# A change to a kernel

A Trainium2 kernel in raw Bass. Each change is traced through the code before it is run; then its result is given, and at the end why.

## The inputs

From the reference program:

~~~python
kernel_name = 'mk_seq_postln_d1_jaxref_r8_859f54'
~~~

The reference program's inputs, by name, type and shape:

~~~text
L0_attn_x: float32 [1, 2048, 128]
L0_attn_Wqkv: float32 [1536, 128]
L0_attn_Wo: float32 [128, 512]
L0_ffn_ln_g: float32 [128]
L0_ffn_ln_b: float32 [128]
L0_ffn_aw1: float32 [128, 512]
L0_ffn_ab1: float32 [512]
L0_ffn_aw2: float32 [512, 128]
L0_ffn_ab2: float32 [128]
L0_ffn_gate_w: float32 [128, 6]
L0_ffn_gate_b: float32 [6]
L0_ffn_ew1: float32 [6, 128, 256]
L0_ffn_eb1: float32 [6, 256]
L0_ffn_ew2: float32 [6, 256, 128]
L0_ffn_eb2: float32 [6, 128]
L0_ffn_gens: float32 [4, 128, 128]
L0_ffn_gc_w: float32 [256, 1]
L0_ffn_gc_b: float32 [1]
~~~

## The kernel

This version passes the check below. Parts that the changes do not touch are left out, as marked.

~~~python
from contextlib import ExitStack
import concourse.bass as bass
from concourse import mybir
F32 = mybir.dt.float32
F32R = mybir.dt.float32r
BF16 = mybir.dt.bfloat16
I32 = mybir.dt.int32
ALU = mybir.AluOpType
ACT = mybir.ActivationFunctionType
AX = mybir.AxisListType
P = 128
T = 2048
E = 128
H = 8
D = 64
CH = 512
NC = T // CH
NT = T // P
TPC = CH // P
NEG = -1e30
LEAD = 22
PAIRS = [2 * (c + 1) for c in range(NC)]
PAIR0 = [sum(PAIRS[:c]) for c in range(NC + 1)]
NP = PAIR0[NC]
UNIT0 = [sum(TPC * (b + 1) for b in range(c)) for c in range(NC + 1)]
NU = UNIT0[NC]
EPS = 1e-5
NA = 4
NX = 6
NXB = 2
NB = NA + NX * NXB
N_SMALL = 9
N_VEC = 5 + NB
NROT = 4
SQUARINGS = 10
HALF = NROT // 2
EARLY = 5
CHOOSE = 12
CHOOSE_TANH = 9
LOGIT_BANK = (5, 7)
EARLY_FEATURES = 3
LAG = 3
RING = 4
NORM_STEPS = (3, 5, 5, 12)
LAYER1 = [P * j if j < NA else 2 * NA * P + P * (j - NA) for j in range(NB)]
LAYER2 = [NA * P + P * j if j < NA else 2 * NA * P + NX * NXB * P + P * (j - NA) for j in range(NB)]
W_COLS = 2 * NB * P
W_PARTS = 8
TURN_AT = {1: 5, 3: 6, 5: 7, 7: 8, 9: 9, 11: 10}
SQUARE_AT = {2: 5, 4: 6, 6: 7, 8: 8, 10: 9}
PRODUCT_AT = {12: 0, 13: 1, 14: 2}
FIRST_TANH_AT = 1
FIRST_WEIGHTS_AT = 3
FEATURES_AT = {0: 2, 2: 3}
LOW_AT = {1: 2, 3: 3}
LOGITS_AT, CHOOSE_AT = 4, 5
CHOOSE_STEPS = (5, 4, 0, 4)
WEIGHTS_AT = {10: 2, 12: 3}
WEIGHTS_LOW_AT = {11: 2, 13: 3}
T_ABEL, T_SPLIT, T_ROTATE, T_NONABEL, T_GATE, T_TANH, T_MIX, T_TURN, T_NORM = 1, 3, 5, 6, 7, 8, 9, 11, 12
def ln_steps(n):
    return 3 * n + 13
def chunk_of(starts, n):
    return max(c for c in range(NC) if starts[c] <= n)
def at(g, per, local):
    i, offset = g
    return i * (2 * per) + (offset * per + local)
def plus(g, n):
    return (g[0], g[1] + n)
def index(g):
    return g[0] * 2 + g[1]
def wait(eng, sem, value):
    if not isinstance(value, int) or value > 0:
        eng.wait_ge(sem, value)
PROJECT = {0: (0, 1), 6: (1, 1), 10: (2, 1), 16: (3, 1)}
OUTPUT = {5: (3, -1), 7: (0, 0), 12: (1, 0), 19: (2, 0)}
V_HIGH, V_LOW = 15, (16, 18)
DONE = {PAIR0[c + 1] + 2: (c, 0) for c in range(NC)}
def due(table, p, after, h):
    for slot, (c, ahead) in table.items():
        if (slot + after) % NP == p:
            of = h + ahead - (slot + after) // NP
            if 0 <= of < H:
                return [(c, of)]
    return []
def units(p, h):
    for n in (2 * p + LEAD, 2 * p + LEAD + 1):
        of, u = (h, n) if n < NU else (h + 1, n - NU)
        if 0 <= of < H:
            yield of, u
def unit_place(u):
    c = chunk_of(UNIT0, u)
    r, j = divmod(u - UNIT0[c], c + 1)
    return c, r, j, (CH if j < c else P * (r + 1))
def bank_in_turn(h, c):
    return (h * NC + c) % 2
def bank_beside(table, h, c):
    (slot, ahead), = [(s, a) for s, (of, a) in table.items() if of == c]
    pair = max((h - ahead) * NP + slot - 2, 0)
    return 1 - bank_in_turn(pair // NP, chunk_of(PAIR0, pair % NP))
def q_place(h, c):
    return (c + h % 2 if c == NC - 1 else c) * CH
def attention(nc, acc, ident, pos, qk, v_all, x, w_qkv, w_o, pe2, load_early):
    with ExitStack() as ctx:
        def sb(name, shape, dt=F32):
            return ctx.enter_context(nc.sbuf_tensor(name, shape, dt))
        def psum(name, shape, dt=F32):
            return ctx.enter_context(nc.psum_tensor(name, shape, dt))
        def sem(name):
            return ctx.enter_context(nc.semaphore(name))
        xh = sb("xh", [P, T], F32R)
        xl = sb("xl", [P, T], F32R)
        wth = sb("wth", [P, H, 2, D], F32R)
        wtl = sb("wtl", [P, H, 2, D], F32R)
        woh = sb("woh", [P, H, E], F32R)
        wol = sb("wol", [P, H, E], F32R)
        v1 = sb("v1", [P, 2, NT, 2 * D], F32R)
        v2 = sb("v2", [P, 2, NT, D], F32R)
        q1 = sb("q1", [P, T + CH], F32R)
        q2 = sb("q2", [P, T + CH], F32R)
        k1 = sb("k1", [P, 2, T], F32R)
        k2 = sb("k2", [P, 2, T], F32R)
        probs = sb("probs", [P, 2, 2, CH])
        probs_h = sb("probs_h", [P, 3, 2, CH], F32R)
        probs_l = sb("probs_l", [P, 2, 2, CH], F32R)
        oh = sb("oh", [P, 2, CH], F32R)
        l_rows = sb("l_rows", [P, 2, CH])
        scaled = sb("scaled", [P, CH])
        m_part = sb("m_part", [P, TPC, NC])
        m_max = sb("m_max", [P, 32])
        m_turn = sb("m_turn", [P, 32])
        l_inv = sb("l_inv", [P, CH // 32])
        ident_b = sb("ident_b", [P, P], BF16)
        mask_kq = sb("mask_kq", [P, 2 * P], BF16)
        wvh, wvl = k1[:, 1, 0:CH], k1[:, 1, CH:2 * CH]
        qk_hi, qk_lo = qk[:, 0, :], qk[:, 1, :]
        sums = slice(D, P)
        x_tok = probs[:].rearrange("p b j q -> p (b j q)").rearrange("p (n e) -> p n e", e=E)
        wq_raw = acc[:, 0:12 * P].rearrange("p (n e) -> p n e", n=12)
        wo_raw = v_all[:, 0, :, :].rearrange("p t d -> p (t d)").rearrange("p (h r d) -> p h r d", h=H, r=2)
        scores = psum("scores", [P, 2, 2, CH])
        max_ps = psum("max_ps", [P, 2, CH])
        out_ps = psum("out_ps", [P, 2, CH])
        def o_ps(h, c):
            return out_ps[:, bank_in_turn(h, c), :]
        def projected_ps(h, c):
            return out_ps[:, bank_beside(PROJECT, h, c), :]
        def output_ps(h, c):
            return out_ps[:, bank_beside(OUTPUT, h, c), :]
        names = """loaded_turned_0 loaded_turned_1 loaded_turned_2 loaded_turned_3 loaded_turned_4 loaded_turned_5
            loaded_turned_6 loaded_w_o loaded_positions identity_made masks_made ones_beside_v_made
            rows_beside_qk_made sum_cleared maxima_cleared setup_turned setup_high_ready setup_low_ready v_projected
            v_copied v_high_ready v_low_ready qk_projected qk_positioned qk_high_ready qk_low_ready
            max_operands_moved score_operands_moved max_scores_ready tile_max_ready row_max_ready row_max_turned
            max_row_moved scores_ready probs_ready probs_high_ready probs_low_ready pv_done
            head_out_high_ready head_out_low_ready sums_turned sums_inverted inverse_turned
            output_projected output_scaled output_added""".split()
        S = {n: sem(n) for n in names}
        block = ctx.enter_context(nc.Block())
        def group(n, hi):
            if n < 3:
                if n == 2:
                    return wvh if hi else wvl
                return (wth if hi else wtl)[:, 4 * n:4 * (n + 1), :, :].rearrange("p h s d -> p (h s d)")
            if n < 7:
                return (xh if hi else xl)[:, (n - 3) * CH:(n - 2) * CH]
            return (woh if hi else wol)[:, 4 * (n - 7):4 * (n - 6), :].rearrange("p h e -> p (h e)")
        def high(n):
            return group(n, True)
        GROUPS = 3 + 4 + 2
        @block.sync
        def _(sp):
            w_rows = w_qkv.rearrange("(h s d) e -> s d h e", h=H, s=3)
            for n in range(2):
                hs = slice(n * H // 2, (n + 1) * H // 2)
                for s in range(2):
                    sp.dma_start(wq_raw[s * D:(s + 1) * D, hs, :], w_rows[s][:, hs, :]).then_inc(S[f"loaded_turned_{n}"], 16)
            v_rows = w_rows[2].rearrange("d (n r) e -> r d n e", r=2)
            for r in range(2):
                sp.dma_start(wq_raw[r * D:(r + 1) * D, H:H + H // 2, :], v_rows[r]).then_inc(S["loaded_turned_2"], 16)
            x_rows = x.rearrange("b (n p) e -> p (b n) e", p=P)
            for c in range(NC):
                ts = slice(TPC * c, TPC * (c + 1))
                sp.dma_start(x_tok[:, ts, :], x_rows[:, ts, :]).then_inc(S[f"loaded_turned_{3 + c}"], 16)
            for r in range(2):
                sp.dma_start(wo_raw[:, :, r, :], w_o.rearrange("e (h d) -> e h d", d=D)).then_inc(S["loaded_w_o"], 16)
            sp.dma_start(pos[:], pe2).then_inc(S["loaded_positions"], 16)
            def move(out, src, signal):
                sp.dma_start(out.bitcast(F32), src.bitcast(F32)).then_inc(S[signal], 16)
            def section(h):
                for p in range(NP):
                    for c, of in due(PROJECT, p, 1, h):
                        ks = slice(c * CH, (c + 1) * CH)
                        qs = slice(q_place(of, c), q_place(of, c) + CH)
                        if of == 1 and c == 0:
                            sp.wait_ge(S["v_projected"], NT)
                        sp.wait_ge(S["qk_high_ready"], of * NC + c + 1)
                        move(k1[0:D, of % 2, ks], qk_hi[D:P, :], "max_operands_moved")
                        move(k1[D:P, of % 2, ks], qk_hi[D:P, :], "max_operands_moved")
                        if c < NC - 1:
                            wait(sp, S["scores_ready"], (of - 1) * NP + PAIR0[c + 1])
                        else:
                            wait(sp, S["scores_ready"], (of - 2) * NP + PAIR0[c + 1])
                        move(q1[0:D, qs], qk_hi[0:D, :], "max_operands_moved")
                        sp.wait_ge(S["qk_low_ready"], of * NC + c + 1)
                        move(q1[D:P, qs], qk_lo[0:D, :], "max_operands_moved")
                        move(q2[0:D, qs], qk_hi[0:D, :], "score_operands_moved")
                        move(k2[0:D, of % 2, ks], qk_lo[D:P, :], "score_operands_moved")
                    for of, u in units(p, h):
                        c = chunk_of(UNIT0, u)
                        if u + 1 == UNIT0[c + 1]:
                            sp.wait_ge(S["row_max_turned"], of * NC + c + 1)
                            row = q2[D:D + 1, q_place(of, c):q_place(of, c) + CH].rearrange("o (r a j) -> o r a j", r=TPC, a=TPC)
                            for a in range(TPC):
                                move(row[:, :, a, :], m_turn[32 * a:32 * a + TPC, :], "max_row_moved")
            sp.wait_ge(S["rows_beside_qk_made"], 3)
            for h in range(-1, H):
                section(h)
            sp.wait_ge(S["qk_positioned"], H * NC)
            sp.wait_ge(S["max_operands_moved"], 64 * H * NC)
            sp.wait_ge(S["score_operands_moved"], 32 * H * NC)
            sp.wait_ge(S["v_low_ready"], 2 * H)
            load_early(sp)
        @block.gpsimd
        def _(pool):
            pool.memset(ident[:], 0.0).then_inc(S["identity_made"], 1)
            pool.wait_ge(S["identity_made"], 1)
            pool.affine_select(out=ident[:], in_=ident[:], compare_op=ALU.not_equal, fill=1.0, base=0,
                               pattern=[[-1, P]], channel_multiplier=1).then_inc(S["identity_made"], 1)
            pool.memset(ident_b[:], 0.0).then_inc(S["masks_made"], 1)
            pool.memset(mask_kq[:], 0.0).then_inc(S["masks_made"], 1)
            pool.wait_ge(S["masks_made"], 2)
            pool.affine_select(out=ident_b[:], in_=ident_b[:], compare_op=ALU.not_equal, fill=1.0, base=0,
                               pattern=[[-1, P]], channel_multiplier=1).then_inc(S["masks_made"], 1)
            pool.affine_select(out=mask_kq[:], in_=mask_kq[:], compare_op=ALU.is_ge, fill=NEG, base=-P,
                               pattern=[[1, 2 * P]], channel_multiplier=-1).then_inc(S["masks_made"], 1)
            pool.wait_ge(S["masks_made"], 4)
            pool.memset(q2[D:P, :].bitcast(F32), 0.0).then_inc(S["rows_beside_qk_made"], 1)
            pool.memset(k2[D:P, :, :].bitcast(F32), 0.0).then_inc(S["rows_beside_qk_made"], 1)
            pool.wait_ge(S["rows_beside_qk_made"], 2)
            pool.memset(k2[D:D + 1, :, :].bitcast(F32), 1.0).then_inc(S["rows_beside_qk_made"], 1)
            pool.wait_ge(S["rows_beside_qk_made"], 3)
            for b in range(2):
                pool.memset(v1[:, b, :, D:2 * D].bitcast(F32), 1.0).then_inc(S["ones_beside_v_made"], 1)
            pool.wait_ge(S["setup_turned"], 3)
            pool.memset(acc[:], 0.0).then_inc(S["sum_cleared"], 1)
            pool.wait_ge(S["sum_cleared"], 1)
            def section(h):
                for p in range(NP):
                    if 0 <= h < H:
                        n = h * NP + p
                        c = chunk_of(PAIR0, p)
                        lo = CH // 2 if p == PAIR0[c + 1] - 1 else 0
                        wait(pool, S["probs_high_ready"], n + 1)
                        wait(pool, S["pv_done"], n - 1)
                        pool.tensor_tensor(probs_l[:, p % 2, :, lo:CH], probs[:, p % 2, :, lo:CH],
                                           probs_h[:, n % 3, :, lo:CH], ALU.subtract).then_inc(S["probs_low_ready"], 1)
                    for c, of in due(OUTPUT, p, 0, h):
                        qs = slice(c * CH, (c + 1) * CH)
                        pool.wait_ge(S["output_scaled"], of * NC + c + 1)
                        wait(pool, S["output_added"], of * NC + c)
                        pool.tensor_tensor(acc[:, qs], acc[:, qs], scaled[:], ALU.add).then_inc(S["output_added"], 1)
            for h in range(H + 1):
                section(h)
        @block.scalar
        def _(act):
            for n in range(GROUPS):
                act.wait_ge(S["setup_turned"], n + 1)
                act.activation(high(n), scores[:, n % 4 // 2, n % 2, :], ACT.Copy).then_inc(S["setup_high_ready"], 1)
            def section(h):
                for p in range(NP):
                    for c, of in due(DONE, p, 0, h):
                        act.wait_ge(S["pv_done"], of * NP + PAIR0[c + 1])
                        wait(act, S["output_projected"], of * NC + c - 1)
                        act.activation(oh[0:D, c % 2, :], o_ps(of, c)[0:D, :], ACT.Copy).then_inc(S["head_out_high_ready"], 1)
                    for c, of in due(PROJECT, p, 1, h):
                        n = of * NC + c
                        act.wait_ge(S["qk_positioned"], n + 1)
                        wait(act, S["max_operands_moved"], 64 * n)
                        wait(act, S["score_operands_moved"], 32 * n)
                        act.activation(qk_hi, projected_ps(of, c), ACT.Copy).then_inc(S["qk_high_ready"], 1)
                    if 0 <= h < H:
                        n = h * NP + p
                        c = chunk_of(PAIR0, p)
                        lo = CH // 2 if p == PAIR0[c + 1] - 1 else 0
                        act.wait_ge(S["scores_ready"], n + 1)
                        wait(act, S["probs_low_ready"], n - 1)
                        act.activation(probs[:, p % 2, :, lo:CH], scores[:, p % 2, :, lo:CH], ACT.Exp,
                                       scale=D ** -0.5).then_inc(S["probs_ready"], 1)
                        wait(act, S["pv_done"], n - 2)
                        act.activation(probs_h[:, n % 3, :, lo:CH], scores[:, p % 2, :, lo:CH], ACT.Exp,
                                       scale=D ** -0.5).then_inc(S["probs_high_ready"], 1)
                    if h < 0 and p < NT:
                        act.wait_ge(S["v_projected"], p + 1)
                        act.activation(v_all[:, :, p, :], scores[:, p % 4 // 2, p % 2, :].rearrange("p (h d) -> p h d", h=H),
                                       ACT.Copy).then_inc(S["v_copied"], 1)
                    if p == V_HIGH and 0 <= h + 1 < H:
                        wait(act, S["pv_done"], h * NP)
                        act.wait_ge(S["v_copied"], NT)
                        act.activation(v1[:, (h + 1) % 2, :, 0:D], v_all[:, h + 1, :, :], ACT.Copy).then_inc(S["v_high_ready"], 1)
            for h in range(-1, H + 1):
                section(h)
        @block.vector
        def _(dve):
            for n in range(GROUPS):
                dve.wait_ge(S["setup_high_ready"], n + 1)
                dve.tensor_tensor(group(n, False), scores[:, n % 4 // 2, n % 2, :], high(n), ALU.subtract).then_inc(S["setup_low_ready"], 1)
            dve.memset(m_max[:], 0.0).then_inc(S["maxima_cleared"], 1)
            dve.wait_ge(S["maxima_cleared"], 1)
            def section(h):
                for p in range(NP):
                    for c, of in due(DONE, p, 0, h):
                        n = of * NC + c
                        wait(dve, S["output_scaled"], n - 1)
                        dve.wait_ge(S["pv_done"], of * NP + PAIR0[c + 1])
                        dve.transpose(l_rows[sums, c % 2, :], o_ps(of, c)[sums, :]).then_inc(S["sums_turned"], 1)
                        dve.wait_ge(S["head_out_high_ready"], n + 1)
                        wait(dve, S["output_projected"], n - 1)
                        dve.tensor_tensor(oh[D:P, c % 2, :], o_ps(of, c)[0:D, :], oh[0:D, c % 2, :], ALU.subtract).then_inc(S["head_out_low_ready"], 1)
                    for c, of in due(PROJECT, p, 1, h):
                        n = of * NC + c
                        dve.wait_ge(S["qk_high_ready"], n + 1)
                        wait(dve, S["max_operands_moved"], 64 * n)
                        wait(dve, S["score_operands_moved"], 32 * n)
                        dve.tensor_tensor(qk_lo, projected_ps(of, c), qk_hi, ALU.subtract).then_inc(S["qk_low_ready"], 1)
                    for c, of in due(DONE, p, 1, h):
                        n = of * NC + c
                        dve.wait_ge(S["sums_turned"], n + 1)
                        wait(dve, S["inverse_turned"], n)
                        for rows in (slice(0, D), sums):
                            dve.reciprocal(l_inv[rows, :], l_rows[sums, c % 2, :].rearrange("p (b j) -> p b j", j=32)[:, :, 0]).then_inc(S["sums_inverted"], 1)
                        dve.wait_ge(S["sums_inverted"], 2 * (n + 1))
                        dve.transpose(l_rows[:, c % 2, :].rearrange("p (b j) -> p b j", j=32),
                                      l_inv[:].unsqueeze(2).to_broadcast([P, CH // 32, 32])).then_inc(S["inverse_turned"], 1)
                    for of, u in units(p, h):
                        c, r, j, width = unit_place(u)
                        if u == UNIT0[c]:
                            wait(dve, S["row_max_ready"], of * NC + c)
                        dve.wait_ge(S["max_scores_ready"], of * NU + u + 1)
                        dve.tensor_reduce(m_part[:, r, j:j + 1], max_ps[:, u % 2, 0:width], AX.X, ALU.max).then_inc(S["tile_max_ready"], 1)
                        if u + 1 == UNIT0[c + 1]:
                            n = of * NC + c
                            dve.wait_ge(S["tile_max_ready"], of * NU + u + 1)
                            wait(dve, S["row_max_turned"], n)
                            dve.tensor_reduce(m_max[:, 0:TPC], m_part[:, :, 0:c + 1], AX.X, ALU.max, negate=True).then_inc(S["row_max_ready"], 1)
                            dve.wait_ge(S["row_max_ready"], n + 1)
                            wait(dve, S["max_row_moved"], 64 * n)
                            dve.transpose(m_turn[:], m_max[:]).then_inc(S["row_max_turned"], 1)
                    for c, of in due(OUTPUT, p, 0, h):
                        n = of * NC + c
                        dve.wait_ge(S["output_projected"], n + 1)
                        dve.wait_ge(S["inverse_turned"], n + 1)
                        wait(dve, S["output_added"], n)
                        dve.tensor_tensor(scaled[:], output_ps(of, c), l_rows[:, c % 2, :], ALU.mult).then_inc(S["output_scaled"], 1)
                    for c, of in due(PROJECT, p, 0, h):
                        dve.wait_ge(S["qk_projected"], of * NC + c + 1)
                        dve.tensor_tensor(projected_ps(of, c), projected_ps(of, c), pos[:, c * CH:(c + 1) * CH], ALU.add).then_inc(S["qk_positioned"], 1)
                    if p in V_LOW and 0 <= h + 1 < H:
                        b, part = (h + 1) % 2, V_LOW.index(p)
                        ts = slice(part * NT // 2, (part + 1) * NT // 2)
                        dve.wait_ge(S["v_high_ready"], h + 2)
                        dve.tensor_tensor(v2[:, b, ts, :], v_all[:, h + 1, ts, :], v1[:, b, ts, 0:D], ALU.subtract).then_inc(S["v_low_ready"], 1)
# ... lines 363 to 366 left out
        def _(pe):
# ... lines 368 to 374 left out
                    pe.wait_ge(S["loaded_w_o"], 32)
                for j in range(4):
                    if n < 3:
                        src = wq_raw[:, 4 * n + j, :]
                    elif n < 7:
                        src = x_tok[:, 4 * (n - 3) + j, :]
                    else:
                        src = wo_raw[:, 4 * (n - 7) + j, :, :].rearrange("p r d -> p (r d)")
                    last = pe.transpose(scores[:, n % 4 // 2, n % 2, j * P:(j + 1) * P], src, ident[:])
                last.then_inc(S["setup_turned"], 1)
            def project_v(n):
                if n == 0:
                    pe.wait_ge(S["setup_low_ready"], GROUPS)
                if n >= 4:
                    pe.wait_ge(S["v_copied"], n - 3)
                ts = slice(n * P, (n + 1) * P)
                for k, (a, w) in enumerate(((xh, wvh), (xh, wvl), (xl, wvh))):
                    last = pe.matmul(scores[:, n % 4 // 2, n % 2, :], a[:, ts], w, start=(k == 0), stop=(k == 2))
                last.then_inc(S["v_projected"], 1)
            def project(h, c):
                xs = slice(c * CH, (c + 1) * CH)
                for k, (w, a) in enumerate(((wth, xh), (wth, xl), (wtl, xh))):
                    last = pe.matmul(projected_ps(h, c), w[:, h, :, :].rearrange("p s d -> p (s d)"), a[:, xs], start=(k == 0), stop=(k == 2))
                last.then_inc(S["qk_projected"], 1)
            def maximum(h, u):
                c, r, j, width = unit_place(u)
                if u == UNIT0[c]:
                    pe.wait_ge(S["max_operands_moved"], 64 * (h * NC + c + 1))
                wait(pe, S["tile_max_ready"], h * NU + u - 1)
                n = max(width, 2 * P)
                ks = slice(j * CH, j * CH + n)
                tile = q_place(h, c) + r * P
                last = pe.matmul(max_ps[:, u % 2, 0:n], q1[:, tile:tile + P], k1[:, h % 2, ks], start=True, stop=(j < c))
                if j == c:
                    last = pe.matmul(max_ps[:, u % 2, width - P:width], mask_kq[:, P:2 * P], ident_b[:], start=False, stop=True)
                last.then_inc(S["max_scores_ready"], 1)
            def output(h, c):
                pe.wait_ge(S["head_out_low_ready"], h * NC + c + 1)
                for part, w in enumerate((woh, wol)):
                    last = pe.matmul(output_ps(h, c), w[:, h, :], oh[:, c % 2, :], start=(part == 0), stop=(part == 1))
                last.then_inc(S["output_projected"], 1)
            def score_pair(h, p):
                c = chunk_of(PAIR0, p)
                b = h % 2
                if p == PAIR0[c]:
                    pe.wait_ge(S["max_row_moved"], 64 * (h * NC + c + 1))
                    pe.wait_ge(S["score_operands_moved"], 32 * (h * NC + c + 1))
                wait(pe, S["probs_high_ready"], h * NP + p - 1)
                for j in range(2):
                    kb = 2 * (p - PAIR0[c]) + j
                    diag = kb - TPC * c
                    lo = P * min(diag, 2) if diag > 0 else 0
                    ks = slice(kb * P, (kb + 1) * P)
                    qs = slice(q_place(h, c) + lo, q_place(h, c) + CH)
                    into = scores[:, p % 2, j, lo:CH]
                    pe.matmul(into, k1[:, b, ks], q1[:, qs], start=True, stop=False)
                    last = pe.matmul(into, k2[:, b, ks], q2[:, qs], start=False, stop=(diag < 0))
                    if diag >= 0:
                        m0 = 0 if diag == 3 else P
                        last = pe.matmul(scores[:, p % 2, j, (diag + 1) * P - (2 * P - m0):(diag + 1) * P], ident_b[:],
                                         mask_kq[:, m0:2 * P], start=False, stop=True)
                last.then_inc(S["scores_ready"], 1)
            held = {0: (), 1: ()}
            def take_bank(b, *released):
                for signal, value in held[b]:
                    pe.wait_ge(S[signal], value)
                held[b] = released
            def pv_pair(h, p):
                n = h * NP + p
                c = chunk_of(PAIR0, p)
                pe.wait_ge(S["probs_low_ready"], n + 1)
                if p == PAIR0[c]:
                    if p == 0:
                        pe.wait_ge(S["v_low_ready"], 2 * (h + 1))
# ... lines 449 to 461 left out
            def section(h):
                for p in range(NP):
                    if 0 <= h < H:
                        score_pair(h, p)
                    for of, u in units(p, h):
                        maximum(of, u)
                    for c, of in due(OUTPUT, p, 0, h):
                        take_bank(bank_beside(OUTPUT, of, c), ("output_scaled", of * NC + c + 1))
                        output(of, c)
                    for c, of in due(PROJECT, p, 0, h):
                        take_bank(bank_beside(PROJECT, of, c), ("qk_low_ready", of * NC + c + 1))
                        project(of, c)
                    if h < 0 and p < NT:
                        project_v(p)
                    if p >= 2 and 0 <= h < H:
                        pv_pair(h, p - 2)
                    if p < 2 and h > 0:
                        pv_pair(h - 1, NP - 2 + p)
# ... lines 480 to 485 left out
def layer_norm(dve, sem, base, src, dst, buf, n):
    stats, mean_var, s, pause = buf
    var, half, guess, t, bits = (s[:, i, 0:n] for i in range(5))
    if not isinstance(base, int) or base > 0:
        dve.wait_ge(sem, base)
    for i in range(n):
# ... lines 492 to 501 left out
    dve.tensor_scalar(var, mean_var[:, 0:n, 1], EPS, None, ALU.add).then_inc(sem, 1)
    yield
    base = base + 2 * n
    dve.wait_ge(sem, base + 1)
    dve.tensor_scalar(bits.bitcast(I32), var.bitcast(I32), 1, None, ALU.logical_shift_right).then_inc(sem, 1)
    yield
    dve.wait_ge(sem, base + 2)
    dve.tensor_scalar(guess.bitcast(I32), bits.bitcast(I32), -1, 0x5F3759DF, ALU.mult, ALU.add).then_inc(sem, 1)
    yield
    for k in range(3):
        dve.wait_ge(sem, base + 3 + 3 * k)
        dve.tensor_tensor(t, guess, guess, ALU.mult).then_inc(sem, 1)
        yield
        dve.wait_ge(sem, base + 4 + 3 * k)
        dve.scalar_tensor_tensor(half, var, -0.5, t, ALU.mult, ALU.mult).then_inc(sem, 1)
        yield
        dve.wait_ge(sem, base + 5 + 3 * k)
        dve.scalar_tensor_tensor(guess, half, 1.5, guess, ALU.add, ALU.mult).then_inc(sem, 1)
        yield
    dve.wait_ge(sem, base + 12)
    for i in range(n):
        dve.tensor_scalar(dst[:, i, :], src[:, i, :], mean_var[:, i, 0:1], guess[:, i:i + 1],
                          ALU.subtract, ALU.mult).then_inc(sem, 1)
        yield
class Early:
    def __init__(self, pos, qk, v_all, sems):
        self.x_in = pos[:].rearrange("p (n e) -> p n e", e=E)
        self.gens = qk[:, 0, :].bitcast(F32).rearrange("p (r j) -> p r j", r=NROT)
        small = qk[:, 1, :].bitcast(F32)
        self.vec_rows = small[0:N_VEC, 0:P]
        self.gw, self.gb, self.gcb = small[:, P:P + NX], small[:, P + NX:P + 2 * NX], small[:, P + 2 * NX:P + 2 * NX + 1]
        free = v_all[:].rearrange("p h t d -> p (h t d)")
        self.w_raw = free[:, 0:W_COLS]
        self.n2, self.y2 = (free[:, a:a + T].rearrange("p (n e) -> p n e", e=E) for a in (W_COLS, W_COLS + T))
        self.sems = sems
    def load(self, sp, x, ln_g, ln_b, aw1, ab1, aw2, ab2, gate_w, gate_b, ew1, eb1, ew2, eb2, gens, gc_w, gc_b):
        S = self.sems
        def row(a, n=1):
            return self.vec_rows[a:a + n, :]
        sp.dma_start(self.x_in, x.rearrange("b (n p) e -> p (b n) e", p=P)).then_inc(S["early_x_loaded"], 16)
        sp.dma_start(self.gens, gens.rearrange("r i j -> i r j")).then_inc(S["early_generators_loaded"], 16)
        small = [(self.gw, gate_w), (self.gb, gate_b.partition_broadcast(P)), (self.gcb, gc_b.partition_broadcast(P)),
                 (row(0), ln_g.rearrange("(o d) -> o d", o=1)), (row(1), ln_b.rearrange("(o d) -> o d", o=1)),
                 (row(2), ab2.rearrange("(o d) -> o d", o=1)), (row(3, 2), gc_w.rearrange("(o d) u -> o (d u)", o=2)),
                 (row(5, NA), ab1.rearrange("(m p) -> m p", p=P)),
                 (row(5 + NA, NX * NXB), eb1.rearrange("e (k p) -> (e k) p", p=P))]
        assert len(small) == N_SMALL
        for dst, src in small:
            sp.dma_start(dst, src).then_inc(S["early_small_loaded"], 16)
        A, X = NA * P, NX * NXB * P
        sp.dma_start(self.w_raw[:, 0:A], aw1).then_inc(S["early_weights_loaded"], 16)
        sp.dma_start(self.w_raw[:, A:2 * A].rearrange("p (m d) -> p m d", m=NA), aw2.rearrange("(m p) d -> p m d", p=P)).then_inc(S["early_weights_loaded"], 16)
        sp.dma_start(self.w_raw[:, 2 * A:2 * A + X].rearrange("p (e h) -> p e h", e=NX), ew1.rearrange("e d h -> d e h")).then_inc(S["early_weights_loaded"], 16)
        sp.dma_start(self.w_raw[:, 2 * A + X:].rearrange("p (e k d) -> p e k d", e=NX, k=NXB),
                     ew2.rearrange("e (k p) d -> p e k d", p=P)).then_inc(S["early_weights_loaded"], 16)
def feed_forward(nc, early, acc, ident, eb2, out):
    with ExitStack() as ctx:
        def sb(name, shape, dt=F32):
            return ctx.enter_context(nc.sbuf_tensor(name, shape, dt))
        def sem(name):
            return ctx.enter_context(nc.semaphore(name))
        w_hi = sb("w_hi", [P, W_COLS], F32R)
        w_lo = sb("w_lo", [P, W_COLS], F32R)
        x_in, gens_sb, vec_rows, w_raw = early.x_in, early.gens, early.vec_rows, early.w_raw
        n2, y2 = early.n2, early.y2
        gw, gb, gcb = early.gw, early.gb, early.gcb
# ... lines 568 to 573 left out
        xn_lo = sb("xn_lo", [P, T], F32R)
        gen = sb("gen", [P, NROT, P])
        gen_t = sb("gen_t", [P, NROT, P])
        gen2_t = sb("gen2_t", [P, NROT, P])
        series = sb("series", [P, NROT, P])
        e_sum = sb("e_sum", [P, NROT, P])
        e_turn = sb("e_turn", [P, NROT, P])
        e_last = sb("e_last", [P, P])
        half_eye = sb("half_eye", [P, P])
# ... lines 583 to 596 left out
        before = sb("before", [P, NX, NX])
# ... lines 598 to 618 left out
        ps = ctx.enter_context(nc.psum_tensor("ps_ffn", [P, 8, CH], F32))
# ... lines 620 to 631 left out
        S = {n: sem("ffn_" + n) for n in names}
# ... lines 633 to 652 left out
        PART = W_COLS // W_PARTS
        @block.gpsimd
        def _(pool):
# ... lines 656 to 659 left out
            pool.wait_ge(S["generator_scaled"], 2)
            pool.tensor_tensor(series[:], series[:], half_eye[:].unsqueeze(1).to_broadcast([P, NROT, P]), ALU.add).then_inc(S["series_steps"], 1)
            for h in range(2):
                hs = half(h)
# ... lines 664 to 676 left out
            def section(c, first=False):
                for j in range(NB):
                    if first and j + 1 == min(PRODUCT_AT):
                        pool.wait_ge(S["squared_exponential_taken"], 2 * SQUARINGS)
                        pool.tensor_tensor(e_last[:], e_sum[:, NROT - 1, :], ident[:], ALU.add).then_inc(S["last_exponential_ready"], 1)
                    if j < NA:
                        pool.wait_ge(S["dense_high_ready"], c * NA + (j + 1))
                    else:
                        pool.wait_ge(S["hidden_high_ready"], c * (NB - NA) + (j - NA + 1))
                    wait(pool, S["second_layer_done"], c * NB + (j - RING + 1))
                    r = j % RING
                    pool.tensor_tensor(hid_lo[:, r, :], hid[:, r, :], hid_hi[:, r, :], ALU.subtract).then_inc(S["hidden_low_ready"], 1)
# ... lines 689 to 752 left out
            def section(c, cur, prev, first=False, second=False):
                for j in range(NB):
                    if cur:
                        bias = ab1_col[:, j:j + 1] if j < NA else eb1_col[:, j - NA:j - NA + 1]
                        act.wait_ge(S["hidden_scores_ready"], c * NB + (j + 1))
                        wait(act, S["hidden_low_ready"], c * NB + (j - RING + 1))
                        act.activation(hid[:, j % RING, :], ps[:, j % 2, :], ACT.Gelu, bias=bias).then_inc(S["hidden_ready"], 1)
                        if j > NA:
                            high(c, j - 1)
                    if first and j == FIRST_TANH_AT:
                        gap_tanh(0)
                    if first and j == FIRST_WEIGHTS_AT:
                        for n in range(2):
                            weights_high(n)
                    if second and j in FEATURES_AT:
                        to_features(FEATURES_AT[j])
                    if second and j == CHOOSE_AT + 2:
                        gap_tanh(1)
                    if second and j in WEIGHTS_AT:
                        weights_high(WEIGHTS_AT[j])
                    if first and j in TURN_AT:
                        turned(TURN_AT[j])
                    if first and j in SQUARE_AT:
                        squared(SQUARE_AT[j])
                    if first and j in PRODUCT_AT:
                        k = PRODUCT_AT[j]
                        act.wait_ge(S["rotation_multiplied"], k + 1)
                        if k < HALF:
                            act.activation(rot[:, k, :], product(0)[:, 0, :], ACT.Copy).then_inc(S["rotation_taken"], 1)
                        else:
                            act.activation(rot_hi[:], product(0)[:, 0, :], ACT.Copy).then_inc(S["rotation_high_ready"], 1)
                    if prev and j == T_ABEL:
                        act.wait_ge(S["second_layer_done"], (c - 1) * NB + NA)
                        wait(act, S["mix_steps"], (c - 1) * 3)
                        act.activation(abel[:], ps[:, 4, :], ACT.Identity, bias=ab2_col).then_inc(S["abel_ready"], 1)
                    if prev and j == T_SPLIT:
                        act.wait_ge(S["moe_summed"], c)
                        wait(act, S["moe_rotated"], c - 1)
                        act.activation(moe_hi[:], ps[:, 5, :], ACT.Copy).then_inc(S["moe_high_ready"], 1)
                    if prev and j == T_NONABEL:
                        act.wait_ge(S["moe_rotated"], c)
                        wait(act, S["gate_summed"], c - 1)
                        wait(act, S["mix_steps"], (c - 1) * 3)
                        act.activation(nonabel[:], ps[:, 6, :], ACT.Copy).then_inc(S["nonabel_ready"], 1)
                    if prev and j == T_TANH:
                        act.wait_ge(S["gate_summed"], c)
                        wait(act, S["mix_steps"], (c - 1) * 3)
                        act.activation(ps[:, 7, :], ps[:, 7, :], ACT.Tanh, scale=0.5, bias=gcb_half[:]).then_inc(S["gate_tanh_ready"], 1)
                if cur:
                    high(c, NB - 1)
# ... lines 803 to 902 left out
            def section(c, cur, prev, first=False, second=False):
                rest, choice = norms(1), choose(1)
                for j in range(NB):
                    if second and j in LOW_AT:
                        input_low(LOW_AT[j])
                    if second and j == CHOOSE_AT:
                        add_gate_bias(1)
                    if second and 0 <= j - CHOOSE_AT < len(CHOOSE_STEPS):
                        for _ in range(CHOOSE_STEPS[j - CHOOSE_AT]):
                            next(choice, None)
                    if second and j in WEIGHTS_LOW_AT:
                        weights_low(WEIGHTS_LOW_AT[j])
                    if first and j == max(PRODUCT_AT) + 1:
                        dve.wait_ge(S["rotation_high_ready"], 1)
                        dve.tensor_tensor(rot_lo[:], product(0)[:, 0, :], rot_hi[:], ALU.subtract).then_inc(S["rotation_low_ready"], 1)
                    for _ in range(5 if first else 0):
                        next(rest, None)
                    if cur and j < NA:
                        r = j % RING
                        dve.wait_ge(S["hidden_ready"], c * NB + (j + 1))
                        wait(dve, S["second_layer_done"], c * NB + (j - RING + 1))
                        dve.tensor_copy(hid_hi[:, r, :], hid[:, r, :]).then_inc(S["dense_high_ready"], 1)
                    if first and j == FIRST_TANH_AT:
                        for _ in first_choice:
                            pass
                    if first and j == FIRST_WEIGHTS_AT:
                        for n in range(2):
                            weights_low(n)
                    if cur and j >= NA:
                        n = j - NA
                        dve.wait_ge(S["hidden_ready"], c * NB + (j + 1))
                        dve.wait_ge(S["expert_weight_spread"], c * NX + (n // NXB + 1))
                        dve.tensor_tensor(hid[:, j % RING, :], hid[:, j % RING, :], ps[:, 2 + n // NXB % 2, :], ALU.mult).then_inc(S["hidden_weighted"], 1)
                    if prev and j == T_SPLIT:
                        dve.wait_ge(S["moe_high_ready"], c)
                        dve.tensor_tensor(moe_lo[:], ps[:, 5, :], moe_hi[:], ALU.subtract).then_inc(S["moe_low_ready"], 1)
                    if prev and j == T_MIX:
                        base = (c - 1) * 3
                        dve.wait_ge(S["nonabel_ready"], c)
                        dve.wait_ge(S["abel_ready"], c)
                        wait(dve, S["mix_steps"], base)
                        dve.tensor_tensor(delta[:], ps[:, 6, :], abel[:], ALU.subtract).then_inc(S["mix_steps"], 1)
                        dve.wait_ge(S["gate_tanh_ready"], c)
                        dve.wait_ge(S["mix_steps"], base + 1)
                        dve.scalar_tensor_tensor(ps[:, 7, :], ps[:, 7, :], 1.0, delta[:], ALU.add, ALU.mult).then_inc(S["mix_steps"], 1)
                        dve.wait_ge(S["mix_steps"], base + 2)
                        wait(dve, S["mixed_turned"], c - 1)
                        dve.scalar_tensor_tensor(mixed[:], ps[:, 7, :], 0.5, abel[:], ALU.mult, ALU.add).then_inc(S["mix_steps"], 1)
                    if prev and j == T_NORM:
                        dve.wait_ge(S["mixed_turned"], c)
                        ts = bass.ds((c - 1) * TPC, TPC)
                        wait(dve, S["last_norm_steps"], ln_steps(TPC) * (c - 1))
                        dve.scalar_tensor_tensor(last_sum[:], y1[:, ts, :], 2.0, ps[:, 6, :].rearrange("p (t e) -> p t e", e=E),
                                                 ALU.mult, ALU.add).then_inc(S["second_residual_ready"], 1)
                        dve.wait_ge(S["second_residual_ready"], c)
                        norm = layer_norm(dve, S["last_norm_steps"], ln_steps(TPC) * (c - 1), last_sum[:], y2[:, ts, :], ln_buf, TPC)
                    if prev and j >= T_NORM:
                        for _ in range(NORM_STEPS[j - T_NORM]):
                            next(norm)
# ... lines 962 to 967 left out
        def _(pe):
# ... lines 969 to 1063 left out
            def section(c, cur, prev, first=False, second=False):
                for j in range(NB):
# ... lines 1066 to 1096 left out
                    if first and j in PRODUCT_AT:
# ... lines 1098 to 1101 left out
                        else:
                            pe.wait_ge(S["rotation_taken"], k)
                        pe.matmul(product(0)[:, 0, :], e_turn[:, NROT - 2 - k, :], rot[:, k - 1, :] if k else e_last[:],
                                  start=True, stop=True).then_inc(S["rotation_multiplied"], 1)
                    if prev and j < LAG:
# ... lines 1107 to 1125 left out
                    if prev and j == T_TURN:
                        pe.wait_ge(S["mix_steps"], 3 * c)
                        for t in range(TPC):
                            last = pe.transpose(ps[:, 6, t * P:(t + 1) * P], mixed[:, t * P:(t + 1) * P], ident[:])
                        last.then_inc(S["mixed_turned"], 1)
            pe.wait_ge(S["residual_ready"], NC)
            pe.wait_ge(S["features_low_ready"], 2)
            pe.wait_ge(S["weights_low_ready"], LAYER2[NA] // PART)
            pe.wait_ge(S["features_ready"], 4)
            pe.wait_ge(S["pick_made"], 1)
            pe.wait_ge(S["weights_cleared"], 1)
            section(0, True, False, first=True)
            section(1, True, True, second=True)
            pe.wait_ge(S["expert_weights_low_ready"], 1 + NC)
            pe.wait_ge(S["features_low_ready"], NC)
            with pe.Fori(2, NC) as c:
                section(c, True, True)
            section(NC, False, True)
def transformer_block(nc, x, w_qkv, w_o, ln_g, ln_b, aw1, ab1, aw2, ab2, gate_w, gate_b, ew1, eb1, ew2, eb2,
                      gens, gc_w, gc_b, pe2, out):
    ffn_arrays = (x, ln_g, ln_b, aw1, ab1, aw2, ab2, gate_w, gate_b, ew1, eb1, ew2, eb2, gens, gc_w, gc_b)
    with ExitStack() as ctx:
        def sb(name, shape, dt=F32):
            return ctx.enter_context(nc.sbuf_tensor(name, shape, dt))
        acc = sb("acc", [P, T])
        ident = sb("ident", [P, P])
        pos = sb("pos", [P, T])
        qk = sb("qk", [P, 2, CH], F32R)
        v_all = sb("v_all", [P, H, NT, D])
        loaded = {name: ctx.enter_context(nc.semaphore(name)) for name in ("early_x_loaded", "early_generators_loaded",
                                                                     "early_small_loaded", "early_weights_loaded")}
        early = Early(pos, qk, v_all, loaded)
        attention(nc, acc, ident, pos, qk, v_all, x, w_qkv, w_o, pe2, lambda sp: early.load(sp, *ffn_arrays))
        feed_forward(nc, early, acc, ident, eb2, out)
_INS = ["L0_attn_x", "L0_attn_Wqkv", "L0_attn_Wo", "L0_ffn_ln_g", "L0_ffn_ln_b", "L0_ffn_aw1", "L0_ffn_ab1",
        "L0_ffn_aw2", "L0_ffn_ab2", "L0_ffn_gate_w", "L0_ffn_gate_b", "L0_ffn_ew1", "L0_ffn_eb1", "L0_ffn_ew2",
        "L0_ffn_eb2", "L0_ffn_gens", "L0_ffn_gc_w", "L0_ffn_gc_b"]
def position_table():
    import numpy as np
    pos = np.arange(T, dtype=np.float32)[:, None]
    div = np.exp(np.arange(0, D, 2, dtype=np.float32) * np.float32(-np.log(10000.0) / D))
    angle = pos * div
    table = np.stack([np.sin(angle), np.cos(angle)], axis=-1).reshape(T, D).astype(np.float32)
    return np.ascontiguousarray(np.concatenate([table.T, table.T], axis=0))
def kernel(**inputs):
    import concourse.bacc as bacc
    import numpy as np
    from concourse.bass_utils import run_bass_kernel_spmd
    nc = bacc.Bacc("TRN2", target_bir_lowering=False, num_devices=1)
    arrays = {name: np.ascontiguousarray(inputs[name]) for name in _INS}
    arrays["positions"] = position_table()
    args = [nc.dram_tensor(name, a.shape, F32, kind="ExternalInput").ap() for name, a in arrays.items()]
    args.append(nc.dram_tensor("out", (1, T, E), F32, kind="ExternalOutput").ap())
    transformer_block(nc, *args)
    result = run_bass_kernel_spmd(nc, [arrays], core_ids=[0])
    return result.results[0]["out"]
~~~

## The check

Each version is built for the chip and then run in the instruction-level simulator with its race detector on. The run must end, and the outputs must be finite and agree with the reference within bounds. A version can fail by a data race, a semaphore race, a deadlock, NaN or inf, wrong values, a read of memory that it has not written, or a refusal by the build. The simulator fills memory that was never written with NaN and refuses most reads of bytes that still belong to an earlier tile.

## Change 1, to the kernel above

~~~diff
--- before.py
+++ after.py
@@ -73,6 +73,7 @@
     if not isinstance(value, int) or value > 0:
         eng.wait_ge(sem, value)
 PROJECT = {0: (0, 1), 6: (1, 1), 10: (2, 1), 16: (3, 1)}
+FIRST_PROJECT = {0: (0, 1), 4: (1, 1), 8: (2, 1), 13: (3, 1)}
 OUTPUT = {5: (3, -1), 7: (0, 0), 12: (1, 0), 19: (2, 0)}
 V_HIGH, V_LOW = 15, (16, 18)
 DONE = {PAIR0[c + 1] + 2: (c, 0) for c in range(NC)}
@@ -80,8 +81,10 @@
     for slot, (c, ahead) in table.items():
         if (slot + after) % NP == p:
             of = h + ahead - (slot + after) // NP
-            if 0 <= of < H:
+            if 0 <= of < H and not (table is PROJECT and of == 0):
                 return [(c, of)]
+    if table is PROJECT and h < 0:
+        return due(FIRST_PROJECT, p, after, h)
     return []
 def units(p, h):
     for n in (2 * p + LEAD, 2 * p + LEAD + 1):
@@ -100,6 +103,10 @@
     return 1 - bank_in_turn(pair // NP, chunk_of(PAIR0, pair % NP))
 def q_place(h, c):
     return (c + h % 2 if c == NC - 1 else c) * CH
+def stage(qk, n):
+    return qk[:, n % 2, 0, :], qk[:, n % 2, 1, :]
+def moves(n, per):
+    return 16 * per * (n // 2 + 1)
 def attention(nc, acc, ident, pos, qk, v_all, x, w_qkv, w_o, pe2, load_early):
     with ExitStack() as ctx:
         def sb(name, shape, dt=F32):
@@ -133,7 +140,6 @@
         ident_b = sb("ident_b", [P, P], BF16)
         mask_kq = sb("mask_kq", [P, 2 * P], BF16)
         wvh, wvl = k1[:, 1, 0:CH], k1[:, 1, CH:2 * CH]
-        qk_hi, qk_lo = qk[:, 0, :], qk[:, 1, :]
         sums = slice(D, P)
         x_tok = probs[:].rearrange("p b j q -> p (b j q)").rearrange("p (n e) -> p n e", e=E)
         wq_raw = acc[:, 0:12 * P].rearrange("p (n e) -> p n e", n=12)
@@ -151,7 +157,7 @@
             loaded_turned_6 loaded_w_o loaded_positions identity_made masks_made ones_beside_v_made
             rows_beside_qk_made sum_cleared maxima_cleared setup_turned setup_high_ready setup_low_ready v_projected
             v_copied v_high_ready v_low_ready qk_projected qk_positioned qk_high_ready qk_low_ready
-            max_operands_moved score_operands_moved max_scores_ready tile_max_ready row_max_ready row_max_turned
+            max_operands_moved_0 max_operands_moved_1 score_operands_moved_0 score_operands_moved_1 max_scores_ready tile_max_ready row_max_ready row_max_turned
             max_row_moved scores_ready probs_ready probs_high_ready probs_low_ready pv_done
             head_out_high_ready head_out_low_ready sums_turned sums_inverted inverse_turned
             output_projected output_scaled output_added""".split()
@@ -192,20 +198,23 @@
                     for c, of in due(PROJECT, p, 1, h):
                         ks = slice(c * CH, (c + 1) * CH)
                         qs = slice(q_place(of, c), q_place(of, c) + CH)
+                        n = of * NC + c
+                        qk_hi, qk_lo = stage(qk, n)
+                        max_moved, score_moved = f"max_operands_moved_{n % 2}", f"score_operands_moved_{n % 2}"
                         if of == 1 and c == 0:
                             sp.wait_ge(S["v_projected"], NT)
                         sp.wait_ge(S["qk_high_ready"], of * NC + c + 1)
-                        move(k1[0:D, of % 2, ks], qk_hi[D:P, :], "max_operands_moved")
-                        move(k1[D:P, of % 2, ks], qk_hi[D:P, :], "max_operands_moved")
+                        move(k1[0:D, of % 2, ks], qk_hi[D:P, :], max_moved)
+                        move(k1[D:P, of % 2, ks], qk_hi[D:P, :], max_moved)
                         if c < NC - 1:
                             wait(sp, S["scores_ready"], (of - 1) * NP + PAIR0[c + 1])
                         else:
                             wait(sp, S["scores_ready"], (of - 2) * NP + PAIR0[c + 1])
-                        move(q1[0:D, qs], qk_hi[0:D, :], "max_operands_moved")
+                        move(q1[0:D, qs], qk_hi[0:D, :], max_moved)
                         sp.wait_ge(S["qk_low_ready"], of * NC + c + 1)
-                        move(q1[D:P, qs], qk_lo[0:D, :], "max_operands_moved")
-                        move(q2[0:D, qs], qk_hi[0:D, :], "score_operands_moved")
-                        move(k2[0:D, of % 2, ks], qk_lo[D:P, :], "score_operands_moved")
+                        move(q1[D:P, qs], qk_lo[0:D, :], max_moved)
+                        move(q2[0:D, qs], qk_hi[0:D, :], score_moved)
+                        move(k2[0:D, of % 2, ks], qk_lo[D:P, :], score_moved)
                     for of, u in units(p, h):
                         c = chunk_of(UNIT0, u)
                         if u + 1 == UNIT0[c + 1]:
@@ -217,8 +226,9 @@
             for h in range(-1, H):
                 section(h)
             sp.wait_ge(S["qk_positioned"], H * NC)
-            sp.wait_ge(S["max_operands_moved"], 64 * H * NC)
-            sp.wait_ge(S["score_operands_moved"], 32 * H * NC)
+            for n in range(H * NC - 2, H * NC):
+                sp.wait_ge(S[f"max_operands_moved_{n % 2}"], moves(n, 4))
+                sp.wait_ge(S[f"score_operands_moved_{n % 2}"], moves(n, 2))
             sp.wait_ge(S["v_low_ready"], 2 * H)
             load_early(sp)
         @block.gpsimd
@@ -275,9 +285,11 @@
                         act.activation(oh[0:D, c % 2, :], o_ps(of, c)[0:D, :], ACT.Copy).then_inc(S["head_out_high_ready"], 1)
                     for c, of in due(PROJECT, p, 1, h):
                         n = of * NC + c
+                        qk_hi, _ = stage(qk, n)
                         act.wait_ge(S["qk_positioned"], n + 1)
-                        wait(act, S["max_operands_moved"], 64 * n)
-                        wait(act, S["score_operands_moved"], 32 * n)
+                        if n >= 2:
+                            act.wait_ge(S[f"max_operands_moved_{n % 2}"], moves(n - 2, 4))
+                            act.wait_ge(S[f"score_operands_moved_{n % 2}"], moves(n - 2, 2))
                         act.activation(qk_hi, projected_ps(of, c), ACT.Copy).then_inc(S["qk_high_ready"], 1)
                     if 0 <= h < H:
                         n = h * NP + p
@@ -319,9 +331,11 @@
                         dve.tensor_tensor(oh[D:P, c % 2, :], o_ps(of, c)[0:D, :], oh[0:D, c % 2, :], ALU.subtract).then_inc(S["head_out_low_ready"], 1)
                     for c, of in due(PROJECT, p, 1, h):
                         n = of * NC + c
+                        qk_hi, qk_lo = stage(qk, n)
                         dve.wait_ge(S["qk_high_ready"], n + 1)
-                        wait(dve, S["max_operands_moved"], 64 * n)
-                        wait(dve, S["score_operands_moved"], 32 * n)
+                        if n >= 2:
+                            dve.wait_ge(S[f"max_operands_moved_{n % 2}"], moves(n - 2, 4))
+                            dve.wait_ge(S[f"score_operands_moved_{n % 2}"], moves(n - 2, 2))
                         dve.tensor_tensor(qk_lo, projected_ps(of, c), qk_hi, ALU.subtract).then_inc(S["qk_low_ready"], 1)
                     for c, of in due(DONE, p, 1, h):
                         n = of * NC + c
@@ -399,7 +413,8 @@
             def maximum(h, u):
                 c, r, j, width = unit_place(u)
                 if u == UNIT0[c]:
-                    pe.wait_ge(S["max_operands_moved"], 64 * (h * NC + c + 1))
+                    n = h * NC + c
+                    pe.wait_ge(S[f"max_operands_moved_{n % 2}"], moves(n, 4))
                 wait(pe, S["tile_max_ready"], h * NU + u - 1)
                 n = max(width, 2 * P)
                 ks = slice(j * CH, j * CH + n)
@@ -418,7 +433,8 @@
                 b = h % 2
                 if p == PAIR0[c]:
                     pe.wait_ge(S["max_row_moved"], 64 * (h * NC + c + 1))
-                    pe.wait_ge(S["score_operands_moved"], 32 * (h * NC + c + 1))
+                    n = h * NC + c
+                    pe.wait_ge(S[f"score_operands_moved_{n % 2}"], moves(n, 2))
                 wait(pe, S["probs_high_ready"], h * NP + p - 1)
                 for j in range(2):
                     kb = 2 * (p - PAIR0[c]) + j
@@ -526,8 +542,8 @@
 class Early:
     def __init__(self, pos, qk, v_all, sems):
         self.x_in = pos[:].rearrange("p (n e) -> p n e", e=E)
-        self.gens = qk[:, 0, :].bitcast(F32).rearrange("p (r j) -> p r j", r=NROT)
-        small = qk[:, 1, :].bitcast(F32)
+        self.gens = qk[:, 0, 0, :].bitcast(F32).rearrange("p (r j) -> p r j", r=NROT)
+        small = qk[:, 0, 1, :].bitcast(F32)
         self.vec_rows = small[0:N_VEC, 0:P]
         self.gw, self.gb, self.gcb = small[:, P:P + NX], small[:, P + NX:P + 2 * NX], small[:, P + 2 * NX:P + 2 * NX + 1]
         free = v_all[:].rearrange("p h t d -> p (h t d)")
@@ -1150,7 +1166,7 @@
         acc = sb("acc", [P, T])
         ident = sb("ident", [P, P])
         pos = sb("pos", [P, T])
-        qk = sb("qk", [P, 2, CH], F32R)
+        qk = sb("qk", [P, 2, 2, CH], F32R)
         v_all = sb("v_all", [P, H, NT, D])
         loaded = {name: ctx.enter_context(nc.semaphore(name)) for name in ("early_x_loaded", "early_generators_loaded",
                                                                      "early_small_loaded", "early_weights_loaded")}
~~~

### Trace

1. Hunks in order.
   - `FIRST_PROJECT` gives new slots 0, 4, 8, 13 for head 0.
   - `due` skips `of == 0` in PROJECT and falls to FIRST_PROJECT when `h < 0`.
   - `stage`/`moves` are added: two copies of qk, and a parity count of moved bytes.
   - `qk_hi, qk_lo` globals are dropped.
   - Two semaphores become four, by parity of n = of*4 + c.
   - SP moves, SP final waits, ACT and DVE write guards, `maximum` and `score_pair` waits are rewritten.
   - `Early` views and the shape of `qk` change to [P, 2, 2, CH].

2. Constants: PAIR0 = 0, 2, 6, 12, 20; NP = 20; UNIT0 = 0, 4, 12, 24, 40; NU = 40. In section -1, `units` gives head 0's u = 0, 1 at p = 9 (2*9+22 = 40), chunk 1 from p = 11, chunk 2 from p = 15, and chunk 3 (u = 24) at section 0, p = 1.

3. `due`, by hand. At h = -1, PROJECT gives of = 0 at each slot and is refused, so the loop falls through to FIRST_PROJECT, where `table is PROJECT` is false and of = -1+1 = 0 is returned. After-0 events land at p = 0, 4, 8, 13; after-1 events at 1, 5, 9, 14. None wraps. At h = 0, PROJECT gives of = 1 at 0, 6, 10, 16 as earlier; the fallback needs `h < 0`. OUTPUT and DONE never match `table is PROJECT`. Each of the 32 values of n occurs once, on every engine alike.

4. Do the earlier slots meet their consumers? `maximum(0, 0)` at p = 9 needs n = 0, moved at p = 1. Chunk 1 at p = 11 needs n = 1 from p = 5; chunk 2 at p = 15 needs n = 2 from p = 9; chunk 3 needs n = 3 from p = 14. All precede in program order.

5. Deadlock question in section -1. PE p = 4: `take_bank` waits qk_low_ready 1, from DVE p = 1, which needs ACT p = 1 and DVE's position add at p = 0. PE p = 8 waits 2 (DVE p = 5). PE p = 13 first issues u = 8, 9, then waits 3 (DVE p = 9, where qk_low stands ahead of the units loop). DVE p = 13 reduces u = 8, 9 and then waits qk_projected 4, matching PE's order. ACT p = 9 waits moves(0), issued by SP at p = 1; ACT p = 14 waits moves(1), from SP p = 5. SP p = 10 waits row_max_turned 1, produced by DVE p = 10 from u = 3. SP p = 14 moves n = 3 before it waits row_max_turned 2. Every edge points backward, so there is no cycle here.

6. Bank for those projections: `bank_beside(PROJECT, 0, c)` still uses PROJECT's slots, max(-20+slot-2, 0) = 0, so bank 1 for all four c. The table mismatch is harmless: in section -1 no pv, OUTPUT or DONE touches out_ps, and each project waits the previous qk_low_ready. That wait also covers ACT's read, since DVE waits qk_high_ready. Head 1 chunk 0, in section 0 p = 0, gets bank 1 as well and waits qk_low_ready 4.

7. Can stage n%2 be overwritten while moves of n still read it? ACT at n >= 2 waits `moves(n - 2, 4)` and `moves(n - 2, 2)`. For n = 2: 64 and 32 on parity 0, exactly four and two DMAs at 16. For n = 3: the same on parity 1. For n = 31: moves(29, 4) = 16*4*15 = 960, fifteen odd values times 64. DVE repeats both waits before writing qk_lo. DVE's earlier read of qk_hi(n-2) is also finished, because the q1[D:P] move was issued only after qk_low_ready n-1. The slot is safe.

8. Semaphore question: with n and n+1 in flight together, could the increments of one fill the count of the other? They are on different semaphores. The pair n and n+2 share one, but SP issues n+2's first move after qk_high_ready n+3, which ACT raises only after both counts for n are full. The Trainium skill's DMA page warns that two in-flight DMAs on one semaphore make intermediate values meaningless; here only the total of a whole n is awaited, and n+2 cannot start before it. Closed by ACT's two guarded waits.

9. The old count for n implied every earlier n; the parity count adds up only the moves of the same parity. `score_pair` of chunk c reads k1, k2 chunks 0..c. PE waits `moves(n, 2)` at `p == PAIR0[c]` for every chunk in order, so chunk c-1's wait already ran on the same PE stream. `maximum` likewise waits at `u == UNIT0[c]` for each c. k1 and q1 reads in `score_pair` rest on the `maximum` wait of the same n, which PE issues earlier (chunk 3: p = 1 against p = 12). All operands are covered.

10. Destination reuse now that two n overlap. n and n+1 write different ks, or different k1/k2 halves when the head changes; q places differ (c = 3 at 3 or 4, c = 0 at 0). Reusing k1 half of head of-2 rests on qk_projected: PE issued all head of-2 scores before projecting head of, and the skill says matmuls complete in program order. q1 and q2 reuse keeps the unchanged scores_ready waits. wvh and wvl in k1 half 1 are guarded by `v_projected` NT at of = 1, c = 0; later chunks follow on SP.

11. End of attention. n = 30 waits parity 0 for 64*16 = 1024 and 512; n = 31 the same on parity 1. Sixteen n per parity make the totals reachable. Then `load_early` writes qk[:, 0, 0] and qk[:, 0, 1], each [P, 512], as before in size; their last readers are n = 30's moves.

12. Names: `n` in `maximum` is reassigned only after its wait; `score_pair` uses `h * NP + p` explicitly; SP, ACT and DVE set n anew in each block. The semaphore list holds both parities of both names. The left-out PE lines, including the rest of pv_pair, are untouched by the diff and not guessed at.

13. Space, in bytes per partition. Shared: acc 8192, ident 512, pos 8192, qk 8192, v_all 32768 = 57856. Attention: x pair 16384, wt and wo pairs 16384, v1 16384, v2 8192, q pair 20480, k pair 32768, probs 8192, probs_h 12288, probs_l 8192, oh 4096, l_rows 4096, scaled 2048, small statistics 384, ident_b and mask_kq 768 = 150656. Sum 208512. The skill gives 224 KiB less 16 KiB scratch, about 208 KiB, leaving about 4,300. It fits, though narrowly. The feed-forward total cannot be formed, as its allocations are partly left out; growth there is also 4096.

14. Weighing: no fault was met. The riskiest new access is ACT's write of the reused stage while moves of n-2 may be reading; `act.wait_ge(S[f"max_operands_moved_{n % 2}"], moves(n - 2, 4))` and its score twin close it. Residual doubt lies in the narrow space margin. The forecast is that the version passes.

Verdict before the run: it passes the check (chance of passing: 91 in 100).

### Result

The version passed the check. It also gave the right result on a Trainium2 chip.

## Why change 1 passed

A near version failed with a semaphore race:

~~~text
SemaphoreRace: PE (I-3924) waits for semaphore $130 max_operands_moved >= 64, which can be met by SP (I-67) (incremented it to 16), SP (I-68) (incremented it to 32), SP (I-69) (incremented it to 48), SP (I-71) (incremented it to 64) and also by SP (I-69) (incremented it to 48), SP (I-71) (incremented it to 64), SP (I-75) (incremented it to 80), SP (I-76) (incremented it to 96): on hardware the wait may pass after either.
~~~

From that version to this one (the hunks that bear on the fault; one other is left out):

~~~diff
--- before.py
+++ after.py
@@ -104,7 +104,8 @@
 def q_place(h, c):
     return (c + h % 2 if c == NC - 1 else c) * CH
-def stage(qk, h, c):
-    n = (h * NC + c) % 2
-    return qk[:, n, 0, :], qk[:, n, 1, :]
+def stage(qk, n):
+    return qk[:, n % 2, 0, :], qk[:, n % 2, 1, :]
+def moves(n, per):
+    return 16 * per * (n // 2 + 1)
 def attention(nc, acc, ident, pos, qk, v_all, x, w_qkv, w_o, pe2, load_early):
     with ExitStack() as ctx:
@@ -157,5 +158,5 @@
             rows_beside_qk_made sum_cleared maxima_cleared setup_turned setup_high_ready setup_low_ready v_projected
             v_copied v_high_ready v_low_ready qk_projected qk_positioned qk_high_ready qk_low_ready
-            max_operands_moved score_operands_moved max_scores_ready tile_max_ready row_max_ready row_max_turned
+            max_operands_moved_0 max_operands_moved_1 score_operands_moved_0 score_operands_moved_1 max_scores_ready tile_max_ready row_max_ready row_max_turned
             max_row_moved scores_ready probs_ready probs_high_ready probs_low_ready pv_done
             head_out_high_ready head_out_low_ready sums_turned sums_inverted inverse_turned
@@ -198,19 +199,21 @@
                         ks = slice(c * CH, (c + 1) * CH)
                         qs = slice(q_place(of, c), q_place(of, c) + CH)
-                        qk_hi, qk_lo = stage(qk, of, c)
+                        n = of * NC + c
+                        qk_hi, qk_lo = stage(qk, n)
+                        max_moved, score_moved = f"max_operands_moved_{n % 2}", f"score_operands_moved_{n % 2}"
                         if of == 1 and c == 0:
                             sp.wait_ge(S["v_projected"], NT)
                         sp.wait_ge(S["qk_high_ready"], of * NC + c + 1)
-                        move(k1[0:D, of % 2, ks], qk_hi[D:P, :], "max_operands_moved")
-                        move(k1[D:P, of % 2, ks], qk_hi[D:P, :], "max_operands_moved")
+                        move(k1[0:D, of % 2, ks], qk_hi[D:P, :], max_moved)
+                        move(k1[D:P, of % 2, ks], qk_hi[D:P, :], max_moved)
                         if c < NC - 1:
                             wait(sp, S["scores_ready"], (of - 1) * NP + PAIR0[c + 1])
                         else:
                             wait(sp, S["scores_ready"], (of - 2) * NP + PAIR0[c + 1])
-                        move(q1[0:D, qs], qk_hi[0:D, :], "max_operands_moved")
+                        move(q1[0:D, qs], qk_hi[0:D, :], max_moved)
                         sp.wait_ge(S["qk_low_ready"], of * NC + c + 1)
-                        move(q1[D:P, qs], qk_lo[0:D, :], "max_operands_moved")
-                        move(q2[0:D, qs], qk_hi[0:D, :], "score_operands_moved")
-                        move(k2[0:D, of % 2, ks], qk_lo[D:P, :], "score_operands_moved")
+                        move(q1[D:P, qs], qk_lo[0:D, :], max_moved)
+                        move(q2[0:D, qs], qk_hi[0:D, :], score_moved)
+                        move(k2[0:D, of % 2, ks], qk_lo[D:P, :], score_moved)
                     for of, u in units(p, h):
                         c = chunk_of(UNIT0, u)
@@ -282,8 +286,9 @@
                     for c, of in due(PROJECT, p, 1, h):
                         n = of * NC + c
-                        qk_hi, _ = stage(qk, of, c)
+                        qk_hi, _ = stage(qk, n)
                         act.wait_ge(S["qk_positioned"], n + 1)
-                        wait(act, S["max_operands_moved"], 64 * (n - 1))
-                        wait(act, S["score_operands_moved"], 32 * (n - 1))
+                        if n >= 2:
+                            act.wait_ge(S[f"max_operands_moved_{n % 2}"], moves(n - 2, 4))
+                            act.wait_ge(S[f"score_operands_moved_{n % 2}"], moves(n - 2, 2))
                         act.activation(qk_hi, projected_ps(of, c), ACT.Copy).then_inc(S["qk_high_ready"], 1)
                     if 0 <= h < H:
@@ -327,8 +332,9 @@
                     for c, of in due(PROJECT, p, 1, h):
                         n = of * NC + c
-                        qk_hi, qk_lo = stage(qk, of, c)
+                        qk_hi, qk_lo = stage(qk, n)
                         dve.wait_ge(S["qk_high_ready"], n + 1)
-                        wait(dve, S["max_operands_moved"], 64 * (n - 1))
-                        wait(dve, S["score_operands_moved"], 32 * (n - 1))
+                        if n >= 2:
+                            dve.wait_ge(S[f"max_operands_moved_{n % 2}"], moves(n - 2, 4))
+                            dve.wait_ge(S[f"score_operands_moved_{n % 2}"], moves(n - 2, 2))
                         dve.tensor_tensor(qk_lo, projected_ps(of, c), qk_hi, ALU.subtract).then_inc(S["qk_low_ready"], 1)
                     for c, of in due(DONE, p, 1, h):
@@ -408,5 +414,6 @@
                 c, r, j, width = unit_place(u)
                 if u == UNIT0[c]:
-                    pe.wait_ge(S["max_operands_moved"], 64 * (h * NC + c + 1))
+                    n = h * NC + c
+                    pe.wait_ge(S[f"max_operands_moved_{n % 2}"], moves(n, 4))
                 wait(pe, S["tile_max_ready"], h * NU + u - 1)
                 n = max(width, 2 * P)
@@ -427,5 +434,6 @@
                 if p == PAIR0[c]:
                     pe.wait_ge(S["max_row_moved"], 64 * (h * NC + c + 1))
-                    pe.wait_ge(S["score_operands_moved"], 32 * (h * NC + c + 1))
+                    n = h * NC + c
+                    pe.wait_ge(S[f"score_operands_moved_{n % 2}"], moves(n, 2))
                 wait(pe, S["probs_high_ready"], h * NP + p - 1)
                 for j in range(2):
~~~

The easiest place to break is the count PE awaits once two stages move at the same time. With `stage(qk, n)`, the moves of n+1 can start while those of n are still in flight. The near version allowed this too, because its ACT guard was `64 * (n - 1)`, which is 0 at n = 1. It still counted both stages on one `max_operands_moved`.

Its message names PE's wait for 64. That wait can be met by SP I-67, I-68, I-69 and I-71, or by I-69 and I-71 together with I-75 and I-76. The last two are likely the two k1 moves of n = 1. PE could then read k1 before the first two moves had landed.

Here `f"max_operands_moved_{n % 2}"` gives n and n+1 separate counts. On one parity, ACT's wait for `moves(n - 2, 4)` comes before `qk_high_ready` of n, and so before SP's next moves there. At n = 2 it waits for 64, the whole of n = 0. The score semaphores follow the same pattern with 32.

The deciding rule follows from the message and the Trainium skill's DMA page: a wait for a count that the moves of either of two in-flight slots can fill is ambiguous, and the page's answer is one semaphore per in-flight slot. Before the change, ACT's wait for `64 * n` let only one stage move at a time.

The trace in hindsight. The forecast was right. Step 8 decided it: n and n+1 use different semaphores, and n+2 cannot start before n's totals are full. Step 7 supplied the guard values, 64 and 32 at n = 2 and 960 at n = 31, which recount correctly. One phrase was false: step 1 calls `moves` a count of moved bytes, while `16 * per * (n // 2 + 1)` is a semaphore value, 16 for each DMA, as step 7 reads it; no conclusion rested on that phrase. Step 13's sum of 208512 bytes, with about 4,300 left, also recounts. Its open feed-forward total rested on left-out allocations, and the passing build settles that it fits. Step 12 left the rest of `pv_pair` open. Step 14 ranked the stage overwrite first, while the near version failed on the shared count that step 8 closes.

To carry over. When a DMA staging buffer is doubled so that two groups of moves overlap, and a wait asks for one group's count and not for the total of both, check that each in-flight group has its own semaphore, and that the next group on that semaphore cannot start before the previous total is reached.
